# A change to a kernel

A Trainium2 kernel in raw Bass. Each change is traced through the code before it is run; then its result is given, and at the end why.

## The inputs

From the reference program:

~~~python
kernel_name = 'mk_seq_preln_d1_jaxref_r4_9ed6d1'
_drawn_inputs = setup_inputs
def setup_inputs(seed: int=0):
    np.random.seed(seed)
    _w = jnp.asarray
    def _L0_attn_setup():
        import jax, jax.numpy as jnp
        import numpy as np
        DIM = 256
        HEADS = 16
        DIM_HEAD = 64
        DIM_INNER = HEADS * DIM_HEAD
        def rms_norm(x, gamma):
            eps = 1e-12
            norm = jnp.maximum(jnp.linalg.norm(x, axis=-1, keepdims=True), eps)
            return x / norm * x.shape[-1] ** 0.5 * (gamma + 1.0)
        key = jax.random.key(seed)
        k1, k2, k3 = jax.random.split(key, 3)
        x = jax.random.normal(k1, (2, 512, DIM), dtype=jnp.float32)
        gamma = jnp.zeros((DIM,), dtype=jnp.float32)
        w_qkv = jax.random.normal(k2, (DIM, DIM_INNER * 3), dtype=jnp.float32) * DIM ** (-0.5)
        w_out = jax.random.normal(k3, (DIM_INNER, DIM), dtype=jnp.float32) * DIM_INNER ** (-0.5)
        return {'x': x, 'gamma': gamma, 'w_qkv': w_qkv, 'w_out': w_out}
    _L0_attn_in = _L0_attn_setup()
    def _L0_ffn_setup():
        import jax, jax.numpy as jnp
        import numpy as np
        NUM_EXPERTS = 8
        TOP_K = 2
        key = jax.random.key(seed)
        ks = jax.random.split(key, 4)
        B, S, H, F = (4, 1024, 256, 1024)
        x = jax.random.normal(ks[0], (B, S, H), dtype=jnp.float32)
        router_w = jax.random.normal(ks[1], (H, NUM_EXPERTS), dtype=jnp.float32) * 0.02
        w1 = jax.random.normal(ks[2], (H, F), dtype=jnp.float32) * 0.02
        b1 = jnp.zeros((F,), dtype=jnp.float32)
        w2 = jax.random.normal(ks[3], (F, H), dtype=jnp.float32) * 0.02
        b2 = jnp.zeros((H,), dtype=jnp.float32)
        return {'x': x, 'router_w': router_w, 'w1': w1, 'b1': b1, 'w2': w2, 'b2': b2}
    _L0_ffn_in = _L0_ffn_setup()
    _d = {'L0_attn_x': _L0_attn_in['x'], 'L0_attn_gamma': _L0_attn_in['gamma'], 'L0_attn_w_qkv': _L0_attn_in['w_qkv'], 'L0_attn_w_out': _L0_attn_in['w_out'], 'L0_ffn_router_w': _L0_ffn_in['router_w'], 'L0_ffn_w1': _L0_ffn_in['w1'], 'L0_ffn_b1': _L0_ffn_in['b1'], 'L0_ffn_w2': _L0_ffn_in['w2'], 'L0_ffn_b2': _L0_ffn_in['b2']}
    _x0 = _d['L0_attn_x']
    _d['L0_attn_x'] = jax.random.normal(jax.random.fold_in(jax.random.key(seed), 1), (8, 512, 256), dtype=_x0.dtype)
    del _x0
    return _d
def setup_inputs(seed=0):
    import zlib
    import numpy as np
    out = dict(_drawn_inputs(seed))
    spreads = {'L0_attn_gamma': (0.0, 0.416), 'L0_ffn_b1': (0.0, 0.1), 'L0_ffn_b2': (0.0, 0.1)}
    factors = {'L0_ffn_router_w': 8.0}
    for name, (base, spread) in spreads.items():
        noise = np.random.default_rng([zlib.crc32(name.encode()), seed]).standard_normal(out[name].shape)
        drawn = base * np.exp(spread * noise) if base else spread * noise
        out[name] = jnp.asarray(drawn.astype(out[name].dtype))
    for name, factor in factors.items():
        out[name] = (out[name] * factor).astype(out[name].dtype)
    return out
~~~

## The kernel

This version passes the check below.

~~~python
from contextlib import ExitStack
import concourse.bass as bass
from concourse import mybir
F32 = mybir.dt.float32
F32R = mybir.dt.float32r
ALU = mybir.AluOpType
ACT = mybir.ActivationFunctionType
AX = mybir.AxisListType
P = 128
B, SEQ, D = 8, 512, 256
HEADS, DH = 16, 64
INNER = HEADS * DH
FF = 1024
EXPERTS = 8
TT = SEQ // P
KT = D // P
FT = FF // P
PAIRS = HEADS // 2
NPAIR = B * PAIRS
NHEAD = B * HEADS
NUNIT = 2 * NHEAD
SPB = 2 * HEADS
LN_EPS = 1e-5
RMS_EPS = 1e-12
SCALE = DH ** -0.5
LN_SLOT = 13
FIRST_STEP = -10
LAST_STEP = NUNIT // 2 + 1
STEPS = NUNIT // 2
SPB_STEPS = SPB // 2
FIRST_SLOT = LN_SLOT - SPB
LAST_SLOT = NUNIT + 3
UP_SLOT = NUNIT
TAIL_UPS = 4
WARM = 26
PS_SCORE = (0, 2)
PS_PT_ODD = 4
PS_PT_EVEN = 6
PS_OUT = 5
PS_AUX = {1: 4, 2: 6, 3: 7}
PS_UP = (0, 1)
PS_XT = 2
PS_ROUTER = 4
PS_DOWN = (5, 6)
PS_LAST_OUT = (7, 6, 5, 4)
def plan_aux():
    plan, index, place_of = {}, {}, []
    for step in range(FIRST_STEP, LAST_STEP + 1):
        b, rel = divmod(step, SPB_STEPS)
        blocks = []
        if step == -4:
            blocks += [(1, "xt", 0, 0), (2, "xt", 0, 1)]
        if step == -3:
            blocks += [(1, "q", 0), (2, "k", 0)]
        if step == 0:
            blocks.append((3, "v", 0, 0))
        if step % 2 == 0 and step // 2 + 1 in range(1, NPAIR):
            blocks += [(1, "q", step // 2 + 1), (2, "k", step // 2 + 1)]
        if step % 4 == 3 and (step + 1) // 4 in range(1, NPAIR // 2):
            blocks.append((1, "v", (step + 1) // 4, 0))
        if step % 4 == 1 and step // 4 in range(NPAIR // 2):
            blocks.append((1, "v", step // 4, 1))
        if rel == 13 and 0 <= b < B:
            blocks += [(2, "xt", b + 1, 0), (3, "xt", b + 1, 1)]
        for half in range(2 * B - 1):
            since = step - (8 * half + 11)
            places = {0: 2, 2: 2, 4: 2, 6: 2} if half % 2 else {0: 2, 3: 3, 4: 2, 6: 2}
            if since in places:
                blocks.append((places[since], "out", half, list(places).index(since)))
        for place, *task in sorted(blocks):
            index[tuple(task)] = len(index)
            place_of.append(place)
            plan.setdefault(step, []).append((index[tuple(task)], place, *task))
    last_out = []
    for tile in range(TT):
        task = ("out", 2 * B - 1, tile)
        index[task] = len(index)
        last_out.append((index[task], 0, *task))
    return plan, index, place_of, last_out
def layer_kernel(nc, x, gamma_cols, w_qkv, w_out, router_w, w1, b1_cols, w2, b2_rows, ident, out):
    aux_at, aux_index, aux_place, last_out = plan_aux()
    x_v = x.rearrange("b (p t) d -> b p t d", t=TT)
    out_v = out.rearrange("b (p t) d -> b p t d", t=TT)
    x1_dram = nc.dram_tensor("x1_scratch", (B, P, TT, D), F32, kind="Internal").ap()
    wqkv_v = w_qkv.rearrange("(k p) n -> p k n", p=P)
    wout_v = w_out.rearrange("(k p) n -> p k n", p=P)
    w1_v = w1.rearrange("(k p) n -> p k n", p=P)
    w2_v = w2.rearrange("(k p) n -> p k n", p=P)
    rw_v = router_w.rearrange("(k p) e -> p k e", p=P)
    with ExitStack() as ctx:
        def sb(name, shape, dt, scope=ctx):
            return scope.enter_context(nc.sbuf_tensor(name, shape, dt))
        def sem(name):
            return ctx.enter_context(nc.semaphore(name))
        ps = ctx.enter_context(nc.psum_tensor("ps", [P, 8, 512], F32))
        wbig = [sb("wbig_hi", [P, KT * 3 * INNER], F32R), sb("wbig_lo", [P, KT * 3 * INNER], F32R)]
        wqkv = [w[:, :].rearrange("p (k n) -> p k n", k=KT) for w in wbig]
        w1s = [w[:, 0:KT * FF].rearrange("p (k n) -> p k n", k=KT) for w in wbig]
        w2s = [w[:, KT * FF:KT * FF + FT * D].rearrange("p (k n) -> p k n", k=FT) for w in wbig]
        identity = sb("identity", [P, P], F32)
        gain = sb("gain", [P, KT], F32)
        gamma_sb = sb("gamma_sb", [P, KT], F32)
        b1_sb = sb("b1_sb", [P, FT], F32)
        rw_sb = sb("rw_sb", [P, KT, EXPERTS], F32)
        rw_parts = sb("rw_parts", [P, KT, 2 * EXPERTS], F32R)
        halves = sb("halves", [P, 2, TT], F32)
        ln_stats = sb("ln_stats", [P, TT, 6], F32)
        ln_mv = sb("ln_mv", [P, TT, 2], F32)
        ln_var = sb("ln_var", [P, 2, TT], F32)
        ln_pow = sb("ln_pow", [P, 2, TT], F32)
        ln_std, ln_rstd = ln_pow[:, 0, :], ln_pow[:, 1, :]
        ln_norm = sb("ln_norm", [P, 3, TT], F32)
        ln_scale = sb("ln_scale", [P, TT], F32)
        wstage = sb("wstage", [P, 1024], F32)
        xin = sb("xin", [P, TT, D], F32)
        xres = sb("xres", [P, TT, D], F32)
        xn = sb("xn", [P, TT, D], F32)
        xT = [sb("xT_hi", [P, KT, SEQ], F32R), sb("xT_lo", [P, KT, SEQ], F32R)]
        QL, QH, KH, KL = range(4)
        nat = sb("nat", [P, 2, 4, SEQ], F32R)
        NPROB = 3
        prob = sb("prob", [P, NPROB, 1024], F32)
        pT = [sb("pT_hi", [P, 2, 2 * TT, 2 * P], F32R), sb("pT_lo", [P, 2, 2 * TT, 2 * P], F32R)]
        att = ctx.enter_context(ExitStack())
        vbuf = sb("vbuf", [P, 2, TT, 4, 2 * DH], F32R, att)
        wout = [sb("wout_hi", [P, PAIRS, D], F32R, att), sb("wout_lo", [P, PAIRS, D], F32R, att)]
        halves_out = sb("halves_out", [P, 2, 2, SEQ], F32, att)
        att_hi_v = sb("att_hi_v", [P, SEQ], F32, att)
        att_lo_v = sb("att_lo_v", [P, SEQ], F32, att)
        NATT = 7
        attT = [sb("attT_hi", [P, NATT, SEQ], F32R, att), sb("attT_lo", [P, NATT, SEQ], F32R, att)]
        negmax = sb("negmax", [P, 4, 2], F32, att)
        rowsum = sb("rowsum", [P, 4, 2], F32, att)
        rowinv = sb("rowinv", [P, 4, 2], F32, att)
        att.close()
        f_x1 = [xin[:, :, :], prob[:, 0, :].rearrange("p (t d) -> p t d", t=TT), xres[:, :, :]]
        f_x2 = xn
        f_xT = [(xT[0], nat[:, 0, 0:2]), (xT[1], nat[:, 0, 2:4])]
        f_h = [prob[:, 1, 0:SEQ], prob[:, 1, SEQ:2 * SEQ], prob[:, 2, 0:SEQ]]
        f_hT = [p[:, :, :, :].rearrange("p a k q -> p (a k q)").rearrange("p (f q) -> p f q", f=FT) for p in pT]
        ffn = ctx.enter_context(ExitStack())
        b2_sb = sb("b2_sb", [P, D], F32, ffn)
        f_y = sb("f_y", [P, 2, 2, D], F32, ffn)
        f_o = sb("f_o", [P, 2, TT, D], F32, ffn)
        r_logitT = sb("r_logitT", [2 * EXPERTS, SEQ], F32, ffn)
        r_half = sb("r_half", [P, TT, EXPERTS], F32, ffn)
        r_logit = sb("r_logit", [P, TT, EXPERTS], F32, ffn)
        r_max = sb("r_max", [P, TT], F32, ffn)
        r_shift = sb("r_shift", [P, TT, EXPERTS], F32, ffn)
        r_exp = sb("r_exp", [P, TT, EXPERTS], F32, ffn)
        r_sum = sb("r_sum", [P, TT], F32, ffn)
        r_inv = sb("r_inv", [P, TT], F32, ffn)
        r_prob = sb("r_prob", [P, TT, EXPERTS], F32, ffn)
        r_top = sb("r_top", [P, TT, 8], F32, ffn)
        r_tsum = sb("r_tsum", [P, TT], F32, ffn)
        r_tinv = sb("r_tinv", [P, TT], F32, ffn)
        r_pair = sb("r_pair", [P, TT, 2], F32, ffn)
        r_weight = sb("r_weight", [P, 2, TT], F32, ffn)
        ffn.close()
        s_const = sem("const_loaded")
        s_router = sem("router_weights_loaded")
        s_b2 = sem("b2_loaded")
        s_x = sem("x_loaded")
        s_xres = sem("residual_loaded")
        s_wload = [sem(f"weights_loaded{i}") for i in range(4)]
        s_warm = sem("warm_operand_set")
        s_whi = sem("weights_hi")
        s_wlo = sem("weights_lo")
        s_wlo_pool = sem("weights_lo_pool")
        s_half = sem("exponents_set")
        s_dve = sem("dve_step")
        s_var = sem("variance_ready")
        s_pow = sem("powers_ready")
        s_xn = sem("xn_ready")
        s_score = sem("scores_done")
        s_max = sem("rowmax_done")
        s_exp = sem("exp_done")
        s_inv = sem("rowinv_done")
        s_prob = sem("probabilities_normalised")
        s_pt = sem("probabilities_transposed")
        s_pthi = sem("pT_hi_done")
        s_ptlo = sem("pT_lo_done")
        s_pv = sem("pv_done")
        s_halves = sem("halves_out_copied")
        s_merge = sem("halves_regrouped")
        s_head = sem("pair_output_added")
        s_atthi = sem("attT_hi_done")
        s_att = sem("attT_done")
        s_auxfull = sem("aux_block_in_psum")
        s_auxhi = sem("aux_hi_done")
        s_aux = sem("aux_block_done")
        s_x1 = sem("x1_stored")
        s_fx1 = [sem(f"f_x1_loaded{i}") for i in range(3)]
        s_fx2 = sem("f_x2_ready")
        s_fxt = sem("f_x2_transposed")
        s_fxthi = sem("f_xT_hi")
        s_fxtlo = sem("f_xT_lo")
        s_frm = sem("router_product")
        s_flt = sem("router_product_copied")
        s_frt = sem("router_logits")
        s_frs = sem("router_shifted")
        s_fre = sem("router_exp")
        s_up = sem("up_done")
        s_gelu = sem("gelu_done")
        s_hhi = sem("hidden_hi")
        s_hlo = sem("hidden_lo")
        s_down = sem("down_done")
        s_fy = sem("down_read")
        s_fo = sem("ffn_out_ready")
        s_out = [sem(f"out_stored{i}") for i in range(2)]
        block = ctx.enter_context(nc.Block())
        def aux_bank(block_no):
            last = block_no - last_out[0][0]
            if last >= 0:
                return PS_LAST_OUT[last]
            return PS_AUX[aux_place[block_no]]
        N_CONST = 2
        N_CHUNKS = 12
        def weight_chunk(i):
            if i < 6:
                cols, k = i // 2, i % 2
                c = slice(cols * INNER, (cols + 1) * INNER)
                return wqkv_v[:, k, c], [w[:, k, c] for w in wqkv]
            if i < 8:
                c = slice((i - 6) * 4, (i - 6) * 4 + 4)
                return wout_v[:, c, :], [w[:, c, :].rearrange("p k n -> p (k n)") for w in wout]
            if i < 10:
                return w1_v[:, i - 8, :], [w[:, i - 8, :] for w in w1s]
            c = slice((i - 10) * 4, (i - 10) * 4 + 4)
            return w2_v[:, c, :], [w[:, c, :].rearrange("p k n -> p (k n)") for w in w2s]
        stage_of = [0, 1, 2, 3, 0, 1] + [3] * (N_CHUNKS - 6)
        nth_in_stage = [stage_of[:i].count(stage_of[i]) for i in range(N_CHUNKS)]
        POOL_CHUNKS = (2, 3, 6, 7, 8, 9, 10, 11)
        slot_of_chunks = {FIRST_SLOT + 4: [0], FIRST_SLOT + 9: [1], -9: [2, 3], -6: [4], -4: [5], 6: [6], 10: [7]}
        slot_of_chunks.update({NUNIT - 6: [8], NUNIT - 4: [9], NUNIT - 2: [10], NUNIT + 2: [11]})
        HIDDEN_SLOTS = [UP_SLOT + 2, UP_SLOT + 3]
        def weight_stage(i):
            return prob[:, stage_of[i], :] if stage_of[i] < NPROB else wstage[:, :]
        def wait_weight_loaded(eng, i):
            eng.wait_ge(s_wload[stage_of[i]], 16 * (nth_in_stage[i] + 1))
        def wait_weight_split(eng, i):
            if i in POOL_CHUNKS:
                eng.wait_ge(s_wlo_pool, POOL_CHUNKS.index(i) + 1)
            else:
                eng.wait_ge(s_wlo, i + 1 - sum(j < i for j in POOL_CHUNKS))
        def load_weight(sp, i):
            if nth_in_stage[i]:
                wait_weight_split(sp, max(j for j in range(i) if stage_of[j] == stage_of[i]))
            sp.dma_start(weight_stage(i), weight_chunk(i)[0]).then_inc(s_wload[stage_of[i]], 16)
        def weight_slots(slot):
            return slot_of_chunks.get(slot, [])
        def ln_task(slot):
            b, step = divmod(slot - LN_SLOT, SPB)
            return (b + 1, step) if step < 9 and 0 <= b + 1 <= B else None
        def aux_of(step):
            blocks = aux_at.get(step, [])
            return [block for block in blocks if block[1] == 1], [block for block in blocks if block[1] > 1]
        def odd_tiles(n):
            t, u = divmod(n, 2)
            return [[p[:, t % 2, :, u * P + r * DH:u * P + (r + 1) * DH] for p in pT] for r in range(2)]
        def even_tile(n):
            t, u = divmod(n, 2)
            return [p[:, t % 2, :, u * P:(u + 1) * P].rearrange("p a (r q) -> p a r q", r=2) for p in pT]
        def v_slots(quad, t):
            return vbuf[:, quad % 2, t].rearrange("p (g h) (x d) -> p g (h x) d", g=2, x=2)
        def bank_blocks(bank):
            return ps[:, bank, :].rearrange("p (a q) -> p a q", a=2 * TT)
        def two_bank_blocks(bank):
            return ps[:, bank:bank + 2, :].rearrange("p r (a q) -> p a r q", a=2 * TT)
        @block.sync
        def _(sp):
            sp.dma_start(xin[:, :, :], x_v[0]).then_inc(s_x, 16)
            load_weight(sp, 0)
            sp.dma_start(identity[:, :], ident).then_inc(s_const, 16)
            sp.dma_start(gamma_sb[:, :], gamma_cols).then_inc(s_const, 16)
            for i in range(1, 7):
                load_weight(sp, i)
            sp.dma_start(b1_sb[:, :], b1_cols).then_inc(s_router, 16)
            for k in range(KT):
                sp.dma_start(rw_sb[:, k, :], rw_v[:, k, :]).then_inc(s_router, 16)
            def regroup(pair):
                src = halves_out[:, pair % 2]
                sp.wait_ge(s_halves, 2 * pair + 2)
                if pair >= 1:
                    sp.wait_ge(s_att, pair)
                sp.dma_start(att_hi_v[0:DH, :], src[0:DH, 0, :]).then_inc(s_merge, 16)
                sp.dma_start(att_hi_v[DH:P, :], src[DH:P, 1, :]).then_inc(s_merge, 16)
                sp.dma_start(att_lo_v[0:DH, :], src[DH:P, 0, :]).then_inc(s_merge, 16)
                sp.dma_start(att_lo_v[DH:P, :], src[0:DH, 1, :]).then_inc(s_merge, 16)
            for slot in range(FIRST_SLOT, LAST_SLOT + 1):
                b, rel = divmod(slot, SPB)
                if rel == 24 and b + 2 < B:
                    sp.wait_ge(s_xn, b + 2)
                    sp.dma_start(xin[:, :, :], x_v[b + 2]).then_inc(s_x, 16)
                if rel == 24 and b + 2 == B:
                    sp.wait_ge(s_xn, B)
                    sp.wait_ge(s_x1, 16)
                    sp.dma_start(f_x1[0], x1_dram[0]).then_inc(s_fx1[0], 16)
                pair = (slot - 7) // 4
                if rel % 4 == 3 and 0 <= pair < NPAIR:
                    regroup(pair)
                if rel == 19 and 1 <= b < B:
                    sp.wait_ge(s_aux, aux_index[("out", 2 * b - 1, TT - 1)] + 1)
                    sp.dma_start(x1_dram[b - 1], xres[:, :, :]).then_inc(s_x1, 16)
                if rel == 20 and 0 <= b < B:
                    if b >= 1:
                        sp.wait_ge(s_x1, 16 * b)
                    sp.dma_start(xres[:, :, :], x_v[b]).then_inc(s_xres, 16)
                for i in weight_slots(slot - 1):
                    if 6 < i + 1 < N_CHUNKS:
                        load_weight(sp, i + 1)
            def load_x1(c):
                sp.dma_start(f_x1[c % 3], x1_dram[c]).then_inc(s_fx1[c % 3], 16)
            def store_out(c, part):
                sp.wait_ge(s_fo, 2 * c + part + 1)
                sp.dma_start(out_v[c][:, 2 * part:2 * part + 2], f_o[:, c % 2, 2 * part:2 * part + 2])\
                    .then_inc(s_out[c % 2], 16)
            sp.wait_ge(s_pt, 2 * NUNIT)
            load_x1(1)
            sp.wait_ge(s_pv, STEPS)
            sp.dma_start(b2_sb[:, :], b2_rows).then_inc(s_b2, 16)
            sp.wait_ge(s_aux, aux_index[("out", 2 * B - 1, TT - 1)] + 1)
            sp.dma_start(x1_dram[B - 1], xres[:, :, :]).then_inc(s_x1, 16)
            sp.wait_ge(s_x1, 16 * B)
            load_x1(2)
            for c in range(B):
                store_out(c, 0)
                store_out(c, 1)
                if c + 3 < B:
                    load_x1(c + 3)
            for i in range(2):
                sp.wait_ge(s_out[i], 32 * (B // 2))
        @block.tensor
        def _(pe):
            def products(dst, stationary, moving, first, last):
                terms = [(0, 0), (1, 0), (0, 1)]
                for n, (i, j) in enumerate(terms):
                    ins = pe.matmul(dst, stationary[i], moving[j], start=first and n == 0,
                                    stop=last and n == len(terms) - 1)
                return ins
            def scores(n):
                pair, tile = divmod(n, TT)
                if tile == 0:
                    pe.wait_ge(s_aux, aux_index[("k", pair)] + 1)
                if n >= 2:
                    pe.wait_ge(s_exp, 2 * (n - 2) + 2)
                q0 = tile * P
                part = nat[:, pair % 2]
                for q_part, k_part in ((QH, KH), (QL, KH)):
                    for h in range(2):
                        rows = slice(h * DH, (h + 1) * DH)
                        pe.matmul(ps[:, PS_SCORE[n % 2] + h, :], part[rows, q_part, q0:q0 + P], part[rows, k_part, :],
                                  start=q_part == QH, stop=False)
                for h in range(2):
                    rows = slice(h * DH, (h + 1) * DH)
                    pe.matmul(ps[:, PS_SCORE[n % 2] + h, :], part[rows, QH, q0:q0 + P], part[rows, KL, :],
                              start=False, stop=True).then_inc(s_score, 1)
            def transpose_prob(n):
                pe.wait_ge(s_prob, 2 * n + 2)
                bank = PS_PT_ODD if n % 2 else PS_PT_EVEN
                step = (n + 3) // 2 if n % 2 else (n + 2) // 2
                before_first, before_rest = aux_of(step - 1)
                if n % 2:
                    if before_first:
                        pe.wait_ge(s_aux, before_first[-1][0] + 1)
                    elif n >= 2:
                        pe.wait_ge(s_ptlo, 2 * (n - 2) + 2)
                    if step >= 3:
                        pe.wait_ge(s_halves, step - 2)
                else:
                    if before_rest:
                        pe.wait_ge(s_aux, before_rest[-1][0] + 1)
                    if n >= 2:
                        pe.wait_ge(s_ptlo, 2 * (n - 2) + 2)
                for a in range(2 * TT):
                    for r in range(2):
                        rows = slice(r * DH, (r + 1) * DH)
                        ins = pe.transpose(ps[:, bank + r, a * DH:(a + 1) * DH],
                                           prob[rows, n % NPROB, a * P:(a + 1) * P], identity[rows, rows])
                        if a == 2 * TT - 1:
                            ins.then_inc(s_pt, 1)
            def weighted_values(t):
                pair = t // 2
                quad = pair // 2
                pe.wait_ge(s_ptlo, 4 * t + 4)
                pe.wait_ge(s_aux, aux_index[("v", quad, 1)] + 1)
                for h in range(2):
                    for part in range(2):
                        for k in range(TT):
                            ins = pe.matmul(ps[:, PS_OUT, h * 2 * P:(h + 1) * 2 * P],
                                            vbuf[:, quad % 2, k, pair % 2 * 2 + h, :],
                                            pT[part][:, t % 2, h * TT + k, :], start=part == 0 and k == 0,
                                            stop=part == 1 and k == TT - 1)
                ins.then_inc(s_pv, 1)
            def aux(step, block_no, place, kind, *args):
                tile = 2 * step - 3 if place == 1 else 2 * step - 2
                same_bank = [j + 1 for j in range(block_no) if aux_bank(j) == aux_bank(block_no)]
                if place and 0 <= tile < NUNIT:
                    pe.wait_ge(s_ptlo, 2 * tile + (1 if place == 1 else 2))
                elif same_bank:
                    pe.wait_ge(s_aux, same_bank[-1])
                if kind in "qk" and args[0] == 0:
                    pe.wait_ge(s_aux, aux_index[("xt", 0, KT - 1)] + 1)
                elif kind in "qkv" and block_no >= 4:
                    pe.wait_ge(s_aux, max(j for (name, *_), j in aux_index.items() if name == "xt" and j < block_no) + 1)
                bank = ps[:, aux_bank(block_no), :]
                if kind == "xt":
                    b, k = args
                    if b < B:
                        pe.wait_ge(s_xn, b + 1)
                    else:
                        pe.wait_ge(s_fx2, 1)
                    if b == 0:
                        pe.wait_ge(s_const, 16 * N_CONST)
                    for t in range(TT):
                        ins = pe.transpose(bank[:, t * P:(t + 1) * P], xn[:, t, k * P:(k + 1) * P],
                                           identity[:, :])
                elif kind in "qk":
                    pair, = args
                    base = (kind == "k") * INNER + pair % PAIRS * P
                    wait_weight_split(pe, 1 if kind == "q" else 3)
                    if kind == "k":
                        pe.wait_ge(s_whi, 4)
                    for k in range(KT):
                        ins = products(bank, [w[:, k, base:base + P] for w in wqkv],
                                       [v[:, k, :] for v in xT], k == 0, k == KT - 1)
                elif kind == "v":
                    quad, part = args
                    base = 2 * INNER + quad % (PAIRS // 2) * 4 * DH
                    wait_weight_split(pe, 5)
                    for t in range(2):
                        c = (2 * part + t) * P
                        for k in range(KT):
                            ins = products(bank[:, t * D:(t + 1) * D], [v[:, k, c:c + P] for v in xT],
                                           [w[:, k, base:base + 4 * DH] for w in wqkv], k == 0, k == KT - 1)
                elif kind == "out":
                    half, tile = args
                    wait_weight_split(pe, 7)
                    for j in range(4):
                        pair = 4 * half + j
                        if tile == 0:
                            pe.wait_ge(s_att, pair + 1)
                        ins = products(bank[:, 0:D],
                                       [a[:, pair % NATT, tile * P:(tile + 1) * P] for a in attT],
                                       [w[:, pair % PAIRS, :] for w in wout], j == 0, j == 3)
                ins.then_inc(s_auxfull, 1)
            def wait_x2_split(c):
                if c == 0:
                    pe.wait_ge(s_aux, aux_index[("xt", B, KT - 1)] + 1)
                else:
                    pe.wait_ge(s_fxtlo, c)
            def transpose_x2(c):
                pe.wait_ge(s_fx2, c + 1)
                if c >= 2:
                    pe.wait_ge(s_fxtlo, c - 1)
                for k in range(KT):
                    for t in range(TT):
                        ins = pe.transpose(ps[:, PS_XT + k, t * P:(t + 1) * P],
                                           f_x2[:, t, k * P:(k + 1) * P], identity[:, :])
                ins.then_inc(s_fxt, 1)
            def route(c):
                wait_x2_split(c)
                if c >= 1:
                    pe.wait_ge(s_frs, c)
                for k in range(KT):
                    for part in range(2):
                        ins = pe.matmul(ps[0:2 * EXPERTS, PS_ROUTER, :], rw_parts[:, k, :],
                                        f_xT[part][c % 2][:, k, :], start=k == 0 and part == 0,
                                        stop=k == KT - 1 and part == 1)
                ins.then_inc(s_frm, 1)
            def transpose_logits(c):
                pe.wait_ge(s_flt, c + 1)
                for t in range(TT):
                    ins = pe.transpose(ps[:, PS_ROUTER, t * 2 * EXPERTS:(t + 1) * 2 * EXPERTS],
                                       r_logitT[:, t * P:(t + 1) * P], identity[0:2 * EXPERTS, 0:2 * EXPERTS])
                ins.then_inc(s_frt, 1)
            def up(c, f):
                n = c * FT + f
                if n == 0:
                    wait_x2_split(0)
                    wait_weight_split(pe, 9)
                    pe.wait_ge(s_exp, 2 * NUNIT - 2)
                if n >= 2:
                    pe.wait_ge(s_gelu, n - 1)
                for k in range(KT):
                    ins = products(ps[:, PS_UP[n % 2], :], [w[:, k, f * P:(f + 1) * P] for w in w1s],
                                   [v[c % 2][:, k, :] for v in f_xT], k == 0, k == KT - 1)
                ins.then_inc(s_up, 1)
            def down(c, tile):
                part, t = divmod(tile, 2)
                if c >= 1 and t == 0:
                    pe.wait_ge(s_fy, 2 * (c - 1) + part + 1)
                for f in range(FT):
                    if tile == 0:
                        pe.wait_ge(s_hlo, c * FT + f + 1)
                    ins = products(ps[:, PS_DOWN[part], t * D:(t + 1) * D],
                                   [h[:, f, tile * P:(tile + 1) * P] for h in f_hT],
                                   [w[:, f, :] for w in w2s], f == 0, f == FT - 1)
                if t == 1:
                    ins.then_inc(s_down, 1)
            pe.wait_ge(s_warm, 1)
            for n in range(WARM):
                pe.matmul(ps[:, PS_SCORE[1], :], pT[0][:, 0, 0, 0:P], pT[0][:, 0, 0:2, :], start=True, stop=True)
            for step in range(FIRST_STEP, LAST_STEP + 1):
                first, rest = aux_of(step)
                tail = 2 * step - UP_SLOT
                if 0 <= 2 * step - 3 < NUNIT:
                    transpose_prob(2 * step - 3)
                for n in (2 * step, 2 * step + 1):
                    if 0 <= n < NUNIT:
                        scores(n)
                if 0 <= 2 * step - 2 < NUNIT:
                    transpose_prob(2 * step - 2)
                for block_of_aux in first:
                    aux(step, *block_of_aux)
                if 0 <= tail < TAIL_UPS:
                    up(0, tail)
                if 0 <= step - 2 < STEPS:
                    weighted_values(step - 2)
                for block_of_aux in rest:
                    aux(step, *block_of_aux)
                if 0 <= tail < TAIL_UPS:
                    up(0, tail + 1)
            route(0)
            for c in range(B):
                for f in range(TAIL_UPS if c == 0 else 0, FT):
                    up(c, f)
                    if c == 0 and f == TAIL_UPS:
                        transpose_logits(0)
                if c == 0:
                    for block_of_out in last_out:
                        if block_of_out == last_out[-1]:
                            pe.wait_ge(s_frs, 1)
                        aux(LAST_STEP + 1, *block_of_out)
                    wait_weight_split(pe, N_CHUNKS - 1)
                if c + 1 < B:
                    transpose_x2(c + 1)
                if c == 0:
                    pe.wait_ge(s_aux, len(aux_index))
                down(c, 0)
                down(c, 1)
                if c + 1 < B:
                    route(c + 1)
                down(c, 2)
                if c + 1 < B:
                    transpose_logits(c + 1)
                down(c, 3)
        @block.scalar
        def _(act):
            def aux_hi(block_no, place, kind, *args):
                if kind == "out":
                    return
                act.wait_ge(s_auxfull, block_no + 1)
                bank = ps[:, aux_bank(block_no), :]
                if kind == "xt":
                    b, k = args
                    scale = gain[:, k:k + 1] if b < B else 1.0
                    ins = act.activation(xT[0][:, k, :], bank, ACT.Copy, scale=scale)
                elif kind == "q":
                    pair, = args
                    if pair >= 2:
                        act.wait_ge(s_score, 2 * TT * (pair - 1))
                    ins = act.activation(nat[:, pair % 2, QH, :], bank, ACT.Copy, scale=SCALE)
                elif kind == "k":
                    pair, = args
                    ins = act.activation(nat[:, pair % 2, KH, :], bank, ACT.Copy)
                elif kind == "v":
                    quad, part = args
                    if part == 0 and quad >= 2:
                        act.wait_ge(s_pv, 4 * (quad - 1))
                    for t in range(2):
                        ins = act.activation(v_slots(quad, 2 * part + t)[:, :, 0::3, :],
                                             bank[:, t * D:(t + 1) * D].rearrange("p (g h d) -> p g h d", g=2, h=2),
                                             ACT.Copy)
                ins.then_inc(s_auxhi, 1)
            def x2_hi(c):
                act.wait_ge(s_fxt, c)
                act.activation(f_xT[0][c % 2][:, :, :], ps[:, PS_XT:PS_XT + 2, :], ACT.Copy).then_inc(s_fxthi, 1)
            def transposed_hi(n):
                t = n // 2
                act.wait_ge(s_pt, 2 * n + 2)
                if n % 2 == 0:
                    if t >= 2:
                        act.wait_ge(s_pv, t - 1)
                    act.activation(even_tile(n)[0], two_bank_blocks(PS_PT_EVEN), ACT.Copy).then_inc(s_pthi, 2)
                    return
                for r in range(2):
                    act.activation(odd_tiles(n)[r][0], bank_blocks(PS_PT_ODD + r), ACT.Copy).then_inc(s_pthi, 1)
            def exp(n):
                act.wait_ge(s_max, n + 1)
                if n >= NPROB:
                    act.wait_ge(s_pt, 2 * (n - NPROB) + 2)
                for j in range(2):
                    act.activation(prob[:, n % NPROB, j * SEQ:(j + 1) * SEQ],
                                   ps[:, PS_SCORE[n % 2] + j, :], ACT.Exp,
                                   bias=negmax[:, n % 4, j:j + 1], accum_out=rowsum[:, n % 4, j:j + 1])\
                        .then_inc(s_exp, 1)
            def copy_halves(t):
                pair, part = divmod(t, 2)
                act.wait_ge(s_pv, t + 1)
                if part == 0 and pair >= 2:
                    act.wait_ge(s_merge, 64 * (pair - 1))
                act.activation(halves_out[:, pair % 2, :, part * 2 * P:(part + 1) * 2 * P],
                               ps[:, PS_OUT, :].rearrange("p (h q) -> p h q", h=2), ACT.Copy).then_inc(s_halves, 1)
            def gelu(n):
                act.wait_ge(s_up, n + 1)
                if n >= 3:
                    act.wait_ge(s_hlo, n - 2)
                act.activation(f_h[n % 3], ps[:, PS_UP[n % 2], :], ACT.Gelu_apprx_tanh,
                               bias=b1_sb[:, n % FT:n % FT + 1]).then_inc(s_gelu, 1)
            def split_weights(slot):
                for i in weight_slots(slot):
                    wait_weight_loaded(act, i)
                    act.activation(weight_chunk(i)[1][0], weight_stage(i), ACT.Copy).then_inc(s_whi, 1)
            for step in range(FIRST_STEP, LAST_STEP + 1):
                for block_of_aux in aux_of(step - 1)[1]:
                    aux_hi(*block_of_aux)
                if 0 <= 2 * step - 3 < NUNIT:
                    transposed_hi(2 * step - 3)
                if 0 <= 2 * step - 2 < NUNIT:
                    transposed_hi(2 * step - 2)
                if 0 <= 2 * step < NUNIT:
                    exp(2 * step)
                split_weights(2 * step)
                for block_of_aux in aux_of(step)[0]:
                    aux_hi(*block_of_aux)
                if 0 <= 2 * step - UP_SLOT < TAIL_UPS:
                    gelu(2 * step - UP_SLOT)
                if 0 <= step - 2 < STEPS:
                    copy_halves(step - 2)
                if 0 <= 2 * step + 1 < NUNIT:
                    exp(2 * step + 1)
                split_weights(2 * step + 1)
                if 0 <= 2 * step - UP_SLOT < TAIL_UPS:
                    gelu(2 * step + 1 - UP_SLOT)
            def copy_logits(c):
                act.wait_ge(s_frm, c + 1)
                act.activation(r_logitT[:, :], ps[0:2 * EXPERTS, PS_ROUTER, :], ACT.Copy).then_inc(s_flt, 1)
            def router_exp(c):
                act.wait_ge(s_frs, c + 1)
                act.activation(r_exp[:, :, :], r_shift[:, :, :], ACT.Exp).then_inc(s_fre, 1)
            copy_logits(0)
            for c in range(B):
                for f in range(TAIL_UPS if c == 0 else 0, FT):
                    gelu(c * FT + f)
                if c == 0:
                    router_exp(0)
                if c + 1 < B:
                    x2_hi(c + 1)
                    copy_logits(c + 1)
                    router_exp(c + 1)
        @block.gpsimd
        def _(pool):
            pool.memset(halves[:, 0, :], 0.5).then_inc(s_half, 1)
            pool.memset(halves[:, 1, :], -0.5).then_inc(s_half, 1)
            pool.wait_ge(s_half, 2)
            def powers(n):
                pool.wait_ge(s_var, n + 1)
                pool.tensor_tensor(ln_pow[:, :, :], ln_var[:, :, :], halves[:, :, :], ALU.pow).then_inc(s_pow, 1)
            def times(dst, src, scalar):
                return pool.tensor_scalar(dst, src, scalar, 1.0, ALU.mult, ALU.mult)
            def hidden_hi(n):
                c, f = divmod(n, FT)
                pool.wait_ge(s_gelu, n + 1)
                if c == 0 and f in (0, TT):
                    pool.wait_ge(s_pv, NHEAD - 1 + f // TT)
                if c >= 1 and f == 0:
                    pool.wait_ge(s_down, 2 * c)
                pool.tensor_scalar(f_hT[0][:, f, :], f_h[n % 3], 1.0, 1.0, ALU.mult, ALU.mult)\
                    .then_inc(s_hhi, 1)
            def normalise_prob(n):
                pool.wait_ge(s_inv, n + 1)
                for j in range(2):
                    p = prob[:, n % NPROB, j * SEQ:(j + 1) * SEQ]
                    times(p, p, rowinv[:, n % 4, j:j + 1]).then_inc(s_prob, 1)
            def attention_out(pair):
                pool.wait_ge(s_merge, 64 * (pair + 1))
                pool.tensor_tensor(att_hi_v[:, :], att_hi_v[:, :], att_lo_v[:, :], ALU.add).then_inc(s_head, 1)
                pool.wait_ge(s_head, pair + 1)
                if pair >= NATT:
                    pool.wait_ge(s_aux, aux_index[("out", (pair - NATT) // 4, TT - 1)] + 1)
                times(attT[0][:, pair % NATT, :], att_hi_v[:, :], 1.0).then_inc(s_atthi, 1)
                pool.wait_ge(s_atthi, pair + 1)
                pool.tensor_tensor(attT[1][:, pair % NATT, :], att_hi_v[:, :], attT[0][:, pair % NATT, :],
                                   ALU.subtract).then_inc(s_att, 1)
            for step in range(FIRST_STEP, LAST_STEP + 1):
                if 0 <= 2 * step - 1 < NUNIT:
                    normalise_prob(2 * step - 1)
                if step % 2 == 0 and 0 <= step // 2 - 2 < NPAIR:
                    attention_out(step // 2 - 2)
                if 0 <= 2 * step < NUNIT:
                    normalise_prob(2 * step)
                for slot in (2 * step, 2 * step + 1):
                    task = ln_task(slot)
                    if task and task[1] == 4:
                        powers(task[0])
                    for i in weight_slots(slot):
                        if i in POOL_CHUNKS:
                            pool.wait_ge(s_whi, i + 1)
                            hi_part, lo_part = weight_chunk(i)[1]
                            pool.tensor_tensor(lo_part, weight_stage(i), hi_part, ALU.subtract)\
                                .then_inc(s_wlo_pool, 1)
                    if slot in HIDDEN_SLOTS:
                        hidden_hi(HIDDEN_SLOTS.index(slot))
            attention_out(NPAIR - 1)
            for c in range(B):
                for f in range(len(HIDDEN_SLOTS) if c == 0 else 0, FT):
                    hidden_hi(c * FT + f)
                    if c == 0 and f == TT:
                        powers(B + 1)
                if c + 2 < B:
                    powers(B + c + 2)
        @block.vector
        def _(dve):
            chain = [0]
            def link(ins):
                chain[0] += 1
                ins.then_inc(s_dve, 1)
                dve.wait_ge(s_dve, chain[0])
            dve.memset(pT[0][:, 0, 0:2, :].bitcast(F32), 0.0).then_inc(s_warm, 1)
            def statistics_step(src, t, last):
                ins = dve.bn_stats(ln_stats[:, t, :], src)
                if last:
                    link(ins)
                    for tile in range(TT):
                        ins = dve.bn_aggr(ln_mv[:, tile, :], ln_stats[:, tile, :])
                    link(ins)
                    dve.tensor_copy(ln_var[:, 0, :], ln_mv[:, :, 1])
                    dve.tensor_scalar(ln_var[:, 1, :], ln_mv[:, :, 1], LN_EPS, None, ALU.add).then_inc(s_var, 1)
            def attention_scale():
                root = float(D) ** 0.5
                link(dve.scalar_tensor_tensor(ln_norm[:, 0, :], ln_std, root, ln_rstd,
                                              ALU.mult, ALU.mult))
                link(dve.tensor_scalar(ln_norm[:, 1, :], ln_norm[:, 0, :], RMS_EPS, None, ALU.max))
                link(dve.reciprocal(ln_norm[:, 2, :], ln_norm[:, 1, :]))
                link(dve.scalar_tensor_tensor(ln_scale[:, :], ln_rstd, root, ln_norm[:, 2, :],
                                              ALU.mult, ALU.mult))
            def normalise(dst, src, t, scale):
                return dve.tensor_scalar(dst, src, ln_mv[:, t, 0:1], scale[:, t:t + 1], ALU.subtract, ALU.mult)
            def lo(dst, full, hi, scale=None):
                if scale is None:
                    return dve.tensor_tensor(dst, full, hi, ALU.subtract)
                return dve.scalar_tensor_tensor(dst, full, scale, hi, ALU.mult, ALU.subtract)
            def aux_done(block_no, place, kind, *args):
                bank = ps[:, aux_bank(block_no), :]
                if kind == "out":
                    half, tile = args
                    dve.wait_ge(s_auxfull, block_no + 1)
                    if half % 2 == 0:
                        dve.wait_ge(s_xres, 16 * (half // 2 + 1))
                    else:
                        dve.wait_ge(s_aux, aux_index[("out", half - 1, tile)] + 1)
                    dve.tensor_tensor(xres[:, tile, :], bank[:, 0:D], xres[:, tile, :], ALU.add)\
                        .then_inc(s_aux, 1)
                    return
                hi_no = sum(1 for k in range(block_no + 1) if aux_kind[k] != "out")
                dve.wait_ge(s_auxhi, hi_no)
                if kind == "xt":
                    k = args[1]
                    scale = gain[:, k:k + 1] if args[0] < B else None
                    ins = lo(xT[1][:, k, :], bank, xT[0][:, k, :], scale)
                elif kind == "q":
                    part = nat[:, args[0] % 2]
                    ins = lo(part[:, QL, :], bank, part[:, QH, :], SCALE)
                elif kind == "k":
                    part = nat[:, args[0] % 2]
                    ins = lo(part[:, KL, :], bank, part[:, KH, :])
                else:
                    quad, part = args
                    for t in range(2):
                        slots = v_slots(quad, 2 * part + t)
                        ins = lo(slots[:, :, 1:3, :],
                                 bank[:, t * D:(t + 1) * D].rearrange("p (g h d) -> p g h d", g=2, h=2),
                                 slots[:, :, 0::3, :])
                ins.then_inc(s_aux, 1)
            aux_kind = [task[0] for task in aux_index]
            def ffn_stats(c, t):
                if t == 0:
                    dve.wait_ge(s_fx1[c % 3], 16 * (c // 3 + 1))
                statistics_step(f_x1[c % 3][:, t, :], t, t == TT - 1)
            def ffn_normalise(c):
                dve.wait_ge(s_pow, B + c + 1)
                if c >= 2:
                    dve.wait_ge(s_fxt, c - 1)
                for t in range(TT):
                    ins = normalise(f_x2[:, t, :], f_x1[c % 3][:, t, :], t, ln_rstd)
                ins.then_inc(s_fx2, 1)
            def ffn_split(c):
                dve.wait_ge(s_fxthi, c)
                lo(f_xT[1][c % 2][:, :, :], ps[:, PS_XT:PS_XT + 2, :], f_xT[0][c % 2][:, :, :]).then_inc(s_fxtlo, 1)
            def transposed_lo(n):
                if n % 2 == 0:
                    hi_part, lo_part = even_tile(n)
                    dve.wait_ge(s_pthi, 2 * n + 2)
                    lo(lo_part, two_bank_blocks(PS_PT_EVEN), hi_part).then_inc(s_ptlo, 2)
                    return
                for r in range(2):
                    hi_part, lo_part = odd_tiles(n)[r]
                    dve.wait_ge(s_pthi, 2 * n + r + 1)
                    lo(lo_part, bank_blocks(PS_PT_ODD + r), hi_part).then_inc(s_ptlo, 1)
            def row_max(n):
                dve.wait_ge(s_score, 2 * n + 2)
                dve.tensor_reduce(negmax[:, n % 4, :], ps[:, PS_SCORE[n % 2]:PS_SCORE[n % 2] + 2, :],
                                  AX.X, ALU.max, negate=True).then_inc(s_max, 1)
            def row_inverse(n):
                dve.wait_ge(s_exp, 2 * n + 2)
                dve.reciprocal(rowinv[:, n % 4, :], rowsum[:, n % 4, :]).then_inc(s_inv, 1)
            def hidden_lo(n):
                dve.wait_ge(s_hhi, n + 1)
                lo(f_hT[1][:, n % FT, :], f_h[n % 3], f_hT[0][:, n % FT, :]).then_inc(s_hlo, 1)
            def slot_tasks(slot):
                if slot in HIDDEN_SLOTS:
                    hidden_lo(HIDDEN_SLOTS.index(slot))
                for i in weight_slots(slot):
                    if i in POOL_CHUNKS:
                        continue
                    dve.wait_ge(s_whi, i + 1)
                    hi_part, lo_part = weight_chunk(i)[1]
                    lo(lo_part, weight_stage(i), hi_part).then_inc(s_wlo, 1)
                task = ln_task(slot)
                if task:
                    b, step = task
                    xb = xin[:, :, :]
                    if step == 0 and b == B:
                        dve.wait_ge(s_fx1[0], 16)
                    elif step == 0:
                        dve.wait_ge(s_x, 16 * (b + 1))
                    if step < 4:
                        statistics_step(xb[:, step, :], step, step == 3)
                    elif step == 6 and b == B:
                        ffn_normalise(0)
                    elif step == 5 and b < B:
                        dve.wait_ge(s_pow, b + 1)
                        attention_scale()
                        if b == 0:
                            dve.wait_ge(s_const, 16 * N_CONST)
                            dve.tensor_scalar(gain[:, :], gamma_sb[:, :], 1.0, None, ALU.add)
                    elif step == 8 and b == B:
                        dve.wait_ge(s_router, 16 * (KT + 1))
                        link(dve.tensor_copy(rw_parts[:, :, 0:EXPERTS], rw_sb[:, :, :]))
                        link(lo(rw_parts[:, :, EXPERTS:], rw_sb[:, :, :], rw_parts[:, :, 0:EXPERTS]))
                    elif step in (6, 8) and b < B:
                        for t in (step - 6, step - 5):
                            ins = normalise(xn[:, t, :], xb[:, t, :], t, ln_scale)
                        if step == 8:
                            ins.then_inc(s_xn, 1)
            for step in range(FIRST_STEP, LAST_STEP + 2):
                if 0 <= 2 * step - 1 < NUNIT:
                    row_inverse(2 * step - 1)
                for block_of_aux in aux_of(step - 1)[1]:
                    aux_done(*block_of_aux)
                if 0 <= 2 * step - 3 < NUNIT:
                    transposed_lo(2 * step - 3)
                if 0 <= 2 * step < NUNIT:
                    row_max(2 * step)
                if 0 <= 2 * step - 2 < NUNIT:
                    transposed_lo(2 * step - 2)
                slot_tasks(2 * step)
                if 0 <= 2 * step < NUNIT:
                    row_inverse(2 * step)
                if 0 <= 2 * step + 1 < NUNIT:
                    row_max(2 * step + 1)
                for block_of_aux in aux_of(step)[0]:
                    aux_done(*block_of_aux)
                slot_tasks(2 * step + 1)
            def routing_shift(c):
                dve.wait_ge(s_frt, c + 1)
                logits = ps[:, PS_ROUTER, 0:TT * 2 * EXPERTS].rearrange("p (t e) -> p t e", t=TT)
                link(dve.tensor_copy(r_half[:, :, :], logits[:, :, EXPERTS:]))
                link(dve.tensor_tensor(r_logit[:, :, :], logits[:, :, 0:EXPERTS], r_half[:, :, :], ALU.add))
                link(dve.tensor_reduce(r_max[:, :], r_logit[:, :, :], AX.X, ALU.max))
                dve.tensor_tensor(r_shift[:, :, :], r_logit[:, :, :],
                                  r_max[:, :].unsqueeze(2).broadcast_to((P, TT, EXPERTS)),
                                  ALU.subtract).then_inc(s_frs, 1)
            def routing_weight(c):
                dve.wait_ge(s_fre, c + 1)
                link(dve.reduce_sum(r_sum[:, :], r_exp[:, :, :], AX.X))
                link(dve.reciprocal(r_inv[:, :], r_sum[:, :]))
                link(dve.tensor_tensor(r_prob[:, :, :], r_exp[:, :, :],
                                       r_inv[:, :].unsqueeze(2).broadcast_to((P, TT, EXPERTS)), ALU.mult))
                for t in range(TT):
                    ins = dve.max(r_top[:, t, :], r_prob[:, t, :])
                link(ins)
                link(dve.tensor_tensor(r_tsum[:, :], r_top[:, :, 0], r_top[:, :, 1], ALU.add))
                link(dve.reciprocal(r_tinv[:, :], r_tsum[:, :]))
                link(dve.tensor_tensor(r_pair[:, :, :], r_top[:, :, 0:2],
                                       r_tinv[:, :].unsqueeze(2).broadcast_to((P, TT, 2)), ALU.mult))
                link(dve.tensor_tensor(r_weight[:, c % 2, :], r_pair[:, :, 0], r_pair[:, :, 1], ALU.add))
            def finish(c, part):
                if c == 0 and part == 0:
                    dve.wait_ge(s_b2, 16)
                dve.wait_ge(s_down, 2 * c + part + 1)
                if part == 0 and c >= 2:
                    dve.wait_ge(s_out[c % 2], 32 * (c // 2))
                y = f_y[:, part]
                dve.tensor_tensor(y, ps[:, PS_DOWN[part], :].rearrange("p (t d) -> p t d", t=2),
                                  b2_sb[:, :].unsqueeze(1).broadcast_to((P, 2, D)), ALU.add).then_inc(s_fy, 1)
                dve.wait_ge(s_fy, 2 * c + part + 1)
                for t in range(2):
                    tile = 2 * part + t
                    ins = dve.scalar_tensor_tensor(f_o[:, c % 2, tile, :], y[:, t, :],
                                                   r_weight[:, c % 2, tile:tile + 1],
                                                   f_x1[c % 3][:, tile, :], ALU.mult, ALU.add)
                ins.then_inc(s_fo, 1)
            for c in range(B):
                first = len(HIDDEN_SLOTS) if c == 0 else 0
                for f in range(first, FT):
                    hidden_lo(c * FT + f)
                    if c == 0 and f in (2, 3):
                        for t in (0, 1):
                            ffn_stats(1, 2 * (f - 2) + t)
                    if c == 0 and f == 4:
                        routing_shift(0)
                if c == 0:
                    ffn_normalise(1)
                    for block_of_out in last_out:
                        aux_done(*block_of_out)
                    routing_weight(0)
                if c + 1 < B:
                    ffn_split(c + 1)
                if c + 2 < B:
                    for t in range(TT):
                        ffn_stats(c + 2, t)
                    ffn_normalise(c + 2)
                if c + 1 < B:
                    routing_shift(c + 1)
                finish(c, 0)
                if c + 1 < B:
                    routing_weight(c + 1)
                finish(c, 1)
def kernel(**inputs):
    import numpy as np
    import concourse.bacc as bacc
    from concourse.bass_utils import run_bass_kernel_spmd
    get = lambda name: np.asarray(inputs[name])
    arrays = {
        "x": get("L0_attn_x"),
        "gamma_cols": np.ascontiguousarray(get("L0_attn_gamma").reshape(KT, P).T),
        "w_qkv": get("L0_attn_w_qkv"),
        "w_out": get("L0_attn_w_out"),
        "router_w": get("L0_ffn_router_w"),
        "w1": get("L0_ffn_w1"),
        "b1_cols": np.ascontiguousarray(get("L0_ffn_b1").reshape(FT, P).T),
        "w2": get("L0_ffn_w2"),
        "b2_rows": np.ascontiguousarray(np.broadcast_to(get("L0_ffn_b2"), (P, D))),
        "ident": np.eye(P, dtype=np.float32),
    }
    arrays = {f"in_{k}": np.ascontiguousarray(v) for k, v in arrays.items()}
    nc = bacc.Bacc("TRN2", target_bir_lowering=False, num_devices=1)
    args = [nc.dram_tensor(k, v.shape, mybir.dt.from_np(v.dtype), kind="ExternalInput").ap()
            for k, v in arrays.items()]
    out = nc.dram_tensor("out_y", (B, SEQ, D), F32, kind="ExternalOutput").ap()
    layer_kernel(nc, *args, out)
    result = run_bass_kernel_spmd(nc, [arrays], core_ids=[0])
    return result.results[0]["out_y"]
~~~

## The check

Each version is built for the chip and then run in the instruction-level simulator with its race detector on. The run must end, and the outputs must be finite and agree with the reference within bounds. A version can fail by a data race, a semaphore race, a deadlock, NaN or inf, wrong values, a read of memory that it has not written, or a refusal by the build. The simulator fills memory that was never written with NaN and refuses most reads of bytes that still belong to an earlier tile.

## Change 1, to the kernel above

~~~diff
--- before.py
+++ after.py
@@ -230,7 +230,7 @@
             return w2_v[:, c, :], [w[:, c, :].rearrange("p k n -> p (k n)") for w in w2s]
         stage_of = [0, 1, 2, 3, 0, 1] + [3] * (N_CHUNKS - 6)
         nth_in_stage = [stage_of[:i].count(stage_of[i]) for i in range(N_CHUNKS)]
-        POOL_CHUNKS = (2, 3, 6, 7, 8, 9, 10, 11)
+        POOL_CHUNKS = (2, 3, 5, 6, 7, 8, 9, 10, 11)
         slot_of_chunks = {FIRST_SLOT + 4: [0], FIRST_SLOT + 9: [1], -9: [2, 3], -6: [4], -4: [5], 6: [6], 10: [7]}
         slot_of_chunks.update({NUNIT - 6: [8], NUNIT - 4: [9], NUNIT - 2: [10], NUNIT + 2: [11]})
         HIDDEN_SLOTS = [UP_SLOT + 2, UP_SLOT + 3]
@@ -590,6 +590,8 @@
                 act.wait_ge(s_max, n + 1)
                 if n >= NPROB:
                     act.wait_ge(s_pt, 2 * (n - NPROB) + 2)
+                else:
+                    wait_weight_split(act, max(i for i in range(N_CHUNKS) if stage_of[i] == n))
                 for j in range(2):
                     act.activation(prob[:, n % NPROB, j * SEQ:(j + 1) * SEQ],
                                    ps[:, PS_SCORE[n % 2] + j, :], ACT.Exp,
~~~

### Trace

1. The hunks:
   - Hunk 1 adds 5 to `POOL_CHUNKS`. The split of chunk 5 (low part into `wbig_lo`, stage `prob[:, 1, :]`) leaves the vector queue for the pool queue. The thresholds of `s_wlo_pool` shift from chunk 6 on.
   - Hunk 2 gives `exp(n)` for n < 3 an `else` wait on the scalar queue, on `s_wlo` or `s_wlo_pool`, before it writes `prob[:, n]`.

2. Thresholds. The pool index is now 2→0, 3→1, 5→2, 6→3, 7→4, 8→5, 9→6, 10→7, 11→8. The vector chunks are 0, 1, 4, with `i + 1 - sum(...)` giving 1, 2, 5−2=3. Pool program order by slot is −9: 2, 3; −4: 5; 6: 6; 10: 7; 250: 8; 252: 9; 254: 10; 258: 11. This matches the tuple, so each count names the right chunk. Totals are 3 on `s_wlo` and 9 on `s_wlo_pool`. The largest waits are 3 and 9 (`N_CHUNKS - 1`), so no threshold is out of reach.

3. Are the new pool instruction's inputs ready? In step −2, slot −4, pool does `pool.wait_ge(s_whi, i + 1)`, which is 6. The scalar queue splits 0 to 5 in order and waits `wait_weight_loaded(act, 5)`, 16·2 on `s_wload[1]`, before the high copy. Both the DMA bytes and the high part therefore precede pool's read. Operands are all SBUF, F32 minus F32R into F32R, the form chunks 2 and 3 use. GpSimd's lack of PSUM access, which the Trainium skill's PSUM page states, is not touched.

4. Vector side: `if i in POOL_CHUNKS: continue` drops the old split together with its wait `s_whi >= 6`. Does later vector work lean on that wait? In `aux_done`, vector work on `xT`, `nat` and `vbuf` waits on `s_auxhi`, and nothing else on that queue reads chunk 5. No dependence is lost.

5. Loads. Chunk 4 waits for chunk 0 (`s_wlo >= 1`) and chunk 5 for chunk 1 (`s_wlo >= 2`). Chunk 6 shares stage 3 with chunk 3 (`s_wlo_pool >= 2`). Chunk 7 waits for chunk 6 (4), and chunk 11 for chunk 10 (8). All are right.

6. PE readers of `wqkv`. A "k" block waits for chunk 3 at 2, "out" for chunk 7 at 5, `up` for chunk 9 at 7. A "v" block uses `wait_weight_split(pe, 5)`. Formerly that was `s_wlo >= 4`, which also covered chunk 4's low part. Now it is `s_wlo_pool >= 3`, which does not cover chunk 4's low part. Is chunk 4's low part (k = 0, columns 2048 to 3071) still ordered before the first "v"?

7. The first "v" is a place 3 block at step 0. Before it, PE runs `scores(0)`, which waits `s_aux >= aux_index[("k", 0)] + 1`. Indices are xt 0, 1, q 2, k 3, so the value is 4. The vector queue signals k 0 in its step −2, through `aux_of(step - 1)[1]`. Chunk 4 sits at slot −6, vector step −3, `slot_tasks(-6)`, earlier in that queue. The Trainium skill's PSUM page calls the VectorE queue strict FIFO, and the code already signals only the last of four `normalise` instructions. The low part thus precedes the fourth `s_aux` increment. Its high part is covered by pool's `s_whi >= 6`. The dropped cover is replaced by this chain.

8. Hunk 2 targets. Stage 0 ends with chunk 4, `s_wlo >= 3`; stage 1 with chunk 5, `s_wlo_pool >= 3`; stage 2 with chunk 2, `s_wlo_pool >= 1`. Without the old vector split, row max 1 would no longer order pool's read of `prob[:, 1]` before `exp(1)`; the new wait does. For n = 3 onward `s_pt` follows `s_prob`, which follows the earlier `exp`.

9. Could these waits close a cycle? `exp(0)` and `exp(1)` are in scalar step 0, `exp(2)` in step 1. Pool finishes chunk 5 in step −2, before any `normalise_prob`. It needs the scalar queue's step −2 copy, which follows k 0, which needs pool chunks 2 and 3 from step −5. Each arrow points backwards in steps.

10. Overlays: chunk 5 occupies flat columns 5120 to 6143 of `wbig`. `w1s` and `w2s` end at 4096, so the later FFN splits never meet it.

11. The riskiest access is PE's read of chunk 4's low part under a wait that no longer names it; `scores(0)`'s `s_aux >= 4` closes it. The stage reuse is closed by the new `exp` wait. The forecast is a pass.

Verdict before the run: it passes the check (chance of passing: 93 in 100).

### Result

The version passed the check. It also gave the right result on a Trainium2 chip.

## Why change 1 passed

A near version failed with a data race:

~~~text
RaceCondition: Single-core race (core 0)
WRITE(prob) without proper synchronization with prior op READ(prob) which is Pool instruction #11, but this WRITE is only synchronized with Pool instructions through #10.
Prior Instruction I-17248 :  PL TensorTensor wait:S[weights_hi]>=6 out=[dt.float32r@wbig_lo_set+5120:[[6144, 128], [1, 1024]]] in=[dt.float32@prob_set+1024:[[3072, 128], [1, 1024]], dt.float32r@wbig_hi_set+5120:[[6144, 128], [1, 1024]]] op=AluOpType.subtract  update:S[weights_lo_pool]++1
[cut]
~~~

From that version to this one:

~~~diff
--- before.py
+++ after.py
@@ -591,4 +591,6 @@
                 if n >= NPROB:
                     act.wait_ge(s_pt, 2 * (n - NPROB) + 2)
+                else:
+                    wait_weight_split(act, max(i for i in range(N_CHUNKS) if stage_of[i] == n))
                 for j in range(2):
                     act.activation(prob[:, n % NPROB, j * SEQ:(j + 1) * SEQ],
~~~

The place most easily broken is the reuse of `prob[:, 1, :]`. Chunk 5 is staged there, and after the change a pool instruction reads it: `pool.tensor_tensor(lo_part, weight_stage(i), hi_part, ALU.subtract)`. `exp(1)` then overwrites that stage on the scalar queue.

For n < 3 the old code had no wait on the split. The vector queue protected it: chunk 5's low part was issued there ahead of `row_max(1)`, and `exp(1)` waits `s_max`. With `if i in POOL_CHUNKS: continue`, that order no longer covers chunk 5.

The added line `wait_weight_split(act, max(i for i in range(N_CHUNKS) if stage_of[i] == n))` restores it. For n = 1 it picks chunk 5, so the wait is `s_wlo_pool >= 3`, which only that read's own increment can complete.

The near version lacks the two `else` lines. Its message names the read: Pool instruction #11, `in=[dt.float32@prob_set+1024...`, `wait:S[weights_hi]>=6`, output at `wbig_lo_set+5120`. That is chunk 5's subtract. The writer is cut from the message; it is likely `exp(1)`, the first later write of that stage. Its order with Pool reached only #10. The deciding rule, that a write must be ordered after a read on another engine, comes from the message.

The trace in hindsight. The forecast was right. Step 8 decided it: it named pool's read of `prob[:, 1]` before `exp(1)` and the new wait that orders them, which the near version's race confirms. Recounted, 3 and 9 increments on `s_wlo` and `s_wlo_pool`, the slots, and the stage targets 4, 5, 2 hold. One sentence is too strong: step 9's "Each arrow points backwards in steps", since pool's chunk 5 in step −2 waits for the scalar queue's copy of the same step −2; no cycle follows, because that copy does not wait on pool's chunk 5. The pass settles, for the checker, step 7's doubt about chunk 4's low part before the first "v", and step 9's about a cycle; the correct chip run agrees with both.

To carry over. When a read of a staging buffer moves to another engine's queue, check whether the buffer's next writer was ordered only through the old queue, and look for a wait on the moved read's own semaphore.
